# A change to a kernel

A Trainium2 kernel in raw Bass. Each change is traced through the code before it is run; then its result is given, and at the end why.

## The inputs

From the reference program:

~~~python
kernel_name = 'mk_dlrm_tower_d1_rec_r8_d5c9ba'
~~~

The reference program's inputs, by name, type and shape:

~~~text
dense_ctx: float32 [512, 16]
ids: int32 [512, 40]
tbl_0: float32 [1250, 32]
tbl_1: float32 [1250, 32]
tbl_2: float32 [12500, 32]
tbl_3: float32 [12500, 32]
tbl_4: float32 [1250, 32]
tbl_5: float32 [1000, 32]
tbl_6: float32 [12500, 32]
tbl_7: float32 [125000, 32]
tbl_8: float32 [1250, 32]
tbl_9: float32 [125000, 32]
tbl_10: float32 [1000, 32]
tbl_11: float32 [1000, 32]
tbl_12: float32 [1000, 32]
tbl_13: float32 [1000, 32]
tbl_14: float32 [12500, 32]
tbl_15: float32 [1000, 32]
tbl_16: float32 [125000, 32]
tbl_17: float32 [12500, 32]
tbl_18: float32 [12500, 32]
tbl_19: float32 [1000, 32]
tbl_20: float32 [125000, 32]
tbl_21: float32 [1250, 32]
tbl_22: float32 [125000, 32]
tbl_23: float32 [1000, 32]
tbl_24: float32 [1250, 32]
tbl_25: float32 [12500, 32]
tbl_26: float32 [1000, 32]
tbl_27: float32 [1250, 32]
tbl_28: float32 [125000, 32]
tbl_29: float32 [12500, 32]
tbl_30: float32 [12500, 32]
tbl_31: float32 [1250, 32]
tbl_32: float32 [1000, 32]
tbl_33: float32 [1250, 32]
tbl_34: float32 [1250, 32]
tbl_35: float32 [12500, 32]
tbl_36: float32 [1000, 32]
tbl_37: float32 [1250, 32]
tbl_38: float32 [12500, 32]
tbl_39: float32 [1000, 32]
W_top1: float32 [796, 512]
b_top1: float32 [512]
W_top2: float32 [512, 256]
b_top2: float32 [256]
W_top3: float32 [256, 1]
L0_rec_bilinear_matrices: float32 [780, 32, 32]
~~~

## The kernel

This version passes the check below.

~~~python
from contextlib import ExitStack
import numpy as np
import concourse.bass as bass
from concourse import mybir
F32 = mybir.dt.float32
F32R = mybir.dt.float32r
I32 = mybir.dt.int32
ALU = mybir.AluOpType
ACT = mybir.ActivationFunctionType
P = 128
D = 32
FB = P // D
B = 512
BT = B // P
F = 40
NK = F // FB
F_PAIRS = F * (F - 1) // 2
DENSE = 16
N1, N2 = 512, 256
M1, M2 = N1 // P, N2 // P
ROWS = [1250, 1250, 12500, 12500, 1250, 1000, 12500, 125000, 1250, 125000, 1000, 1000, 1000, 1000, 12500, 1000, 125000,
        12500, 12500, 1000, 125000, 1250, 125000, 1000, 1250, 12500, 1000, 1250, 125000, 12500, 12500, 1250, 1000, 1250,
        1250, 12500, 1000, 1250, 12500, 1000]
OH_BLOCKS = 2
OH_ROWS = 1000
OH_CHUNKS = 8
OH_P = OH_ROWS // OH_CHUNKS
OH_FIELDS = [f for f in range(F) if ROWS[f] == OH_ROWS][:FB * OH_BLOCKS]
ORDER = OH_FIELDS + [f for f in range(F) if f not in OH_FIELDS]
def tile_plan():
    tiles = []
    for k in range(NK):
        for s in range(FB):
            targets = list(range(k if s == 0 else k + 1))
            tiles += [(k, s, i) for i in (targets if s % 2 == 0 else targets[::-1])]
    return tiles
TILES = tile_plan()
NT = len(TILES)
NG = NT // 2
assert NT % 2 == 0
NBURST = -(-NT // FB)
BPC = D // FB
NC = -(-NBURST // BPC)
SLOTS = NK * (NK + 1) // 2
LAST_GROUP = {}
FIRST_TILE = {}
for _t, (_k, _s, _i) in enumerate(TILES):
    LAST_GROUP[_k, _s] = _t // 2
    FIRST_TILE.setdefault((_k, _s), _t)
E_RING, W_RING, WS_RING, PROD_RING, OH_RING = 4, 2, 5, 4, 8
XT_AFTER = {2: 0, 3: 1, 4: 4, 5: 6, 6: 8, 7: 9, 8: 8, 9: 8}
SEL_AFTER = {2: 2, 3: 3, 4: 6, 5: 8, 6: 10, 7: 11, 8: 10, 9: 10}
def step_plan():
    of_block = [[] for _ in range(NK)]
    for g in range(NG):
        of_block[TILES[2 * g + 1][0]].append(g)
    steps = []
    bursts = 0
    for k in range(NK):
        for step in ("transpose", "restack"):
            if (step, k) not in steps:
                steps.append((step, k))
        for n, g in enumerate(of_block[k]):
            steps.append(("group", g))
            while 2 * bursts + 1 <= g - 2:
                steps.append(("burst", bursts))
                bursts += 1
            if XT_AFTER.get(k + 1, NG) == n:
                steps.append(("transpose", k + 1))
            if SEL_AFTER.get(k + 1, NG) == n:
                steps.append(("restack", k + 1))
    steps += [("burst", m) for m in range(bursts, NBURST)]
    return steps
STEPS = step_plan()
def z_row(t, target):
    m = t // FB
    return P * (m // BPC) + D * (t % FB) + FB * (m % BPC) + target
def dlrm_tower(nc, ids, ids_t, tables, w_pairs, dense_t, w1, b1, w2, b2, w3, out):
    ctx = ExitStack()
    with ctx:
        def sb(name, shape, dt=F32):
            return ctx.enter_context(nc.sbuf_tensor(name, shape, dt))
        def sem(name):
            return ctx.enter_context(nc.semaphore(name))
        idx = sb("idx", [P, BT * F], I32)
        emb = sb("emb", [P, E_RING, BT, P])
        tbl_oh = sb("tbl_oh", [P, FB * OH_BLOCKS, OH_CHUNKS, D])
        ids_oh = sb("ids_oh", [P, FB, B], I32)
        ramp = sb("ramp", [P, OH_CHUNKS])
        hot = sb("hot", [P, OH_RING, B])
        x_part = sb("x_part", [P, 2, 2, B], F32R)
        sel = sb("sel", [P, 2, FB, P], F32R)
        xt = sb("xt", [P, NK, B])
        mov = sb("mov", [P, 2, FB, B], F32R)
        w_raw = sb("w_raw", [P, W_RING, NK * P])
        w_hi = sb("w_hi", [P, W_RING, NK * P], F32R)
        w_lo = sb("w_lo", [P, W_RING, NK * P], F32R)
        w_st = sb("w_st", [P, WS_RING, NK * P], F32R)
        prod = sb("prod", [P, PROD_RING, 2 * B])
        ones = sb("ones", [P, BPC * D])
        ident = sb("ident", [P, P])
        zt = sb("zt", [P, NC, B])
        dense_sb = sb("dense_sb", [DENSE, B])
        w1_sb = sb("w1_sb", [P, NC, N1])
        w1d_sb = sb("w1d_sb", [DENSE, N1])
        w2_sb = sb("w2_sb", [P, M1, N2])
        w3_sb = sb("w3_sb", [P, M2])
        b1_sb = sb("b1_sb", [P, M1])
        b2_sb = sb("b2_sb", [P, M2])
        h1 = prod[:, 0:2, :].rearrange("p r (h b) -> p (r h) b", b=B)
        h2 = prod[:, 2, :].rearrange("p (h b) -> p h b", b=B)
        y_sb = prod[0:1, 3, 0:B]
        ps_t = [ctx.enter_context(nc.psum_tensor(f"ps_t{n}", [P, 2 * B], F32)) for n in range(2)]
        ps_tr = [ctx.enter_context(nc.psum_tensor(f"ps_tr{n}", [P, B], F32)) for n in range(2)]
        ps_z = [ctx.enter_context(nc.psum_tensor(f"ps_z{n}", [P, B], F32)) for n in range(2)]
        ids_in = sem("ids_in")
        gathered = [sem(f"gathered{k}") for k in range(NK)]
        w_in = [sem(f"w_in{n}") for n in range(W_RING)]
        w_hi_made, w_lo_made = sem("w_hi_made"), sem("w_lo_made")
        restacked = [sem(f"restacked{n}") for n in range(WS_RING)]
        mlp_in = sem("mlp_in")
        ident_zero, ident_made = sem("ident_zero"), sem("ident_made")
        ones_zero, ones_made = sem("ones_zero"), sem("ones_made")
        sel_zero, sel_made, ramp_made = sem("sel_zero"), sem("sel_made"), sem("ramp_made")
        ids_oh_in = [sem(f"ids_oh_in{k}") for k in range(OH_BLOCKS)]
        tbl_in = [sem(f"tbl_in{k}") for k in range(OH_BLOCKS)]
        hot_made, hot_used = sem("hot_made"), sem("hot_used")
        x_hi_made, x_lo_made = sem("x_hi_made"), sem("x_lo_made")
        transposed = sem("transposed")
        moved = sem("moved")
        t_made = sem("t_made")
        multiplied = sem("multiplied")
        summed = sem("summed")
        z_moved = sem("z_moved")
        h1_made, h1_act, h1_dve = sem("h1_made"), sem("h1_act"), sem("h1_dve")
        h2_made, h2_act, h2_dve = sem("h2_made"), sem("h2_act"), sem("h2_dve")
        y_made, y_moved, y_out = sem("y_made"), sem("y_moved"), sem("y_out")
        block = ctx.enter_context(nc.Block())
        def slot0(k):
            return k * (k + 1) // 2
        @block.sync
        def _(sp):
            sp.dma_start(idx[:, :].rearrange("p (t f) -> p t f", t=BT),
                         ids.rearrange("(t p) f -> p t f", p=P)).then_inc(ids_in, 16)
            def load_weights(k):
                n = (k + 1) * P
                if k >= W_RING:
                    sp.wait_ge(w_hi_made, k - W_RING + 1)
                    sp.wait_ge(w_lo_made, k - W_RING + 1)
                sp.dma_start(w_raw[:, k % W_RING, 0:n],
                             w_pairs[:, slot0(k) * P:slot0(k) * P + n]).then_inc(w_in[k % W_RING], 16)
            for k in range(W_RING):
                load_weights(k)
                if k < OH_BLOCKS:
                    for s in range(FB):
                        sp.dma_start(tbl_oh[0:OH_P, FB * k + s, :, :],
                                     tables[ORDER[FB * k + s]].rearrange("(p c) d -> p c d", c=OH_CHUNKS)).then_inc(tbl_in[k], 16)
            for k in range(NK):
                n = (k + 1) * P
                for s in range(FB):
                    stage = FB * k + s
                    slot = stage % WS_RING
                    if s == 0:
                        sp.wait_ge(w_hi_made, k + 1)
                        sp.wait_ge(w_lo_made, k + 1)
                    if stage >= WS_RING:
                        before = divmod(stage - WS_RING, FB)
                        if before in LAST_GROUP:
                            sp.wait_ge(t_made, LAST_GROUP[before] + 1)
                        else:
                            sp.wait_ge(restacked[slot], 64)
                    for c in range(4):
                        part = w_hi if c < 2 else w_lo
                        sp.dma_start(w_st[c * D:(c + 1) * D, slot, 0:n].bitcast(F32),
                                     part[s * D:(s + 1) * D, k % W_RING, 0:n].bitcast(F32)).then_inc(restacked[slot], 16)
                if k + W_RING < NK:
                    load_weights(k + W_RING)
                if k == 0:
                    sp.dma_start(w1_sb[:, :, :], w1[0:NC * P, :].rearrange("(c p) n -> p c n", p=P)).then_inc(mlp_in, 16)
                    sp.dma_start(w1d_sb[:, :], w1[NC * P:NC * P + DENSE, :]).then_inc(mlp_in, 16)
                    sp.dma_start(dense_sb[:, :], dense_t).then_inc(mlp_in, 16)
                    sp.dma_start(w2_sb[:, :, :], w2.rearrange("(c p) n -> p c n", p=P)).then_inc(mlp_in, 16)
                    sp.dma_start(w3_sb[:, :], w3).then_inc(mlp_in, 16)
                    sp.dma_start(b1_sb[:, :], b1).then_inc(mlp_in, 16)
                    sp.dma_start(b2_sb[:, :], b2).then_inc(mlp_in, 16)
            sp.wait_ge(y_moved, 1)
            sp.dma_start(out.rearrange("b o -> o b"), y_sb[:, :]).then_inc(y_out, 16)
            sp.wait_ge(y_out, 16)
        MLP_LOADS = 7 * 16
        @block.gpsimd
        def _(pool):
            nc.gpsimd.memset(ident[:, :], 0.0).then_inc(ident_zero, 1)
            pool.wait_ge(ident_zero, 1)
            nc.gpsimd.affine_select(out=ident[:, :], in_=ident[:, :], compare_op=ALU.not_equal, fill=1.0,
                                    base=0, pattern=[[-1, P]], channel_multiplier=1).then_inc(ident_made, 1)
            nc.gpsimd.iota(ramp[:, :], pattern=[[1, OH_CHUNKS]], base=0, channel_multiplier=OH_CHUNKS,
                           allow_small_or_imprecise_dtypes=True).then_inc(ramp_made, 1)
            pool.wait_ge(ids_in, 16)
            for k in range(OH_BLOCKS, NK):
                if k >= OH_BLOCKS + E_RING:
                    pool.wait_ge(transposed, (FB + 1) * (k - E_RING) + 1)
                for u in range(FB):
                    field = ORDER[FB * k + u]
                    for t in range(BT):
                        at = t * F + field
                        nc.gpsimd.indirect_dma_start(
                            emb[:, k % E_RING, t, u * D:(u + 1) * D], None, tables[field],
                            bass.IndirectOffsetOnAxis(ap=idx[:, at:at + 1], axis=0)).then_inc(gathered[k], 16)
        GATHERED = FB * BT * 16
        @block.scalar
        def _(act):
            def split_weights(k):
                act.wait_ge(w_in[k % W_RING], 16 * (k // W_RING + 1))
                if k >= W_RING:
                    for stage in range(FB * (k - W_RING), FB * (k - W_RING + 1)):
                        act.wait_ge(restacked[stage % WS_RING], 64 * (stage // WS_RING + 1))
                n = (k + 1) * P
                nc.scalar.activation(w_hi[:, k % W_RING, 0:n], w_raw[:, k % W_RING, 0:n], ACT.Copy).then_inc(w_hi_made, 1)
            def load_ids(k):
                for s in range(FB):
                    at = ids_t[ORDER[FB * k + s]:ORDER[FB * k + s] + 1, :].broadcast_to([OH_P, B])
                    act.dma_start(ids_oh[0:OH_P, s, :], at).then_inc(ids_oh_in[k], 16)
            load_ids(0)
            for k in range(W_RING):
                split_weights(k)
            for what, k in STEPS:
                if what == "transpose":
                    if 1 <= k and k + 1 < NK:
                        split_weights(k + 1)
                    n = (FB + 1) * k
                    act.wait_ge(transposed, n + 1)
                    nc.scalar.activation(x_part[:, k % 2, 0, :], ps_tr[n % 2][:, :], ACT.Copy).then_inc(x_hi_made, 1)
                    nc.scalar.activation(xt[:, k, :], ps_tr[n % 2][:, :], ACT.Copy).then_inc(moved, 1)
                    if k + 1 < OH_BLOCKS:
                        act.wait_ge(hot_made, OH_CHUNKS * FB * (k + 1))
                        load_ids(k + 1)
                elif what == "restack":
                    for s in range(FB):
                        n = (FB + 1) * k + 1 + s
                        act.wait_ge(transposed, n + 1)
                        if (k - 2, s) in LAST_GROUP:
                            act.wait_ge(t_made, LAST_GROUP[k - 2, s] + 1)
                        nc.scalar.activation(mov[:, k % 2, s, :], ps_tr[n % 2][:, :], ACT.Copy).then_inc(moved, 1)
                elif what == "burst" and (k % BPC == BPC - 1 or k == NBURST - 1):
                    c = k // BPC
                    act.wait_ge(summed, k + 1)
                    nc.scalar.activation(zt[:, c, :], ps_z[c % 2][:, :], ACT.Copy).then_inc(z_moved, 1)
            act.wait_ge(mlp_in, MLP_LOADS)
            for m in range(0, M1, 2):
                act.wait_ge(h1_made, m + 1)
                nc.scalar.activation(h1[:, m, :], ps_t[m // 2][:, 0:B], ACT.Relu, bias=b1_sb[:, m:m + 1]).then_inc(h1_act, 1)
            act.wait_ge(h2_made, 1)
            nc.scalar.activation(h2[:, 0, :], ps_tr[0][:, :], ACT.Relu, bias=b2_sb[:, 0:1]).then_inc(h2_act, 1)
        @block.vector
        def _(dve):
            nc.vector.memset(ones[:, :], 0.0).then_inc(ones_zero, 1)
            dve.wait_ge(ones_zero, 1)
            nc.vector.memset(sel[:, :, :, :].bitcast(F32), 0.0).then_inc(sel_zero, 1)
            for g in range(FB):
                nc.vector.memset(ones[g * D:(g + 1) * D, g::D + FB], 1.0).then_inc(ones_made, 1)
            def split_weights(k):
                n = (k + 1) * P
                dve.wait_ge(w_hi_made, k + 1)
                if k >= W_RING:
                    for stage in range(FB * (k - W_RING), FB * (k - W_RING + 1)):
                        dve.wait_ge(restacked[stage % WS_RING], 64 * (stage // WS_RING + 1))
                nc.vector.tensor_tensor(w_lo[:, k % W_RING, 0:n], w_raw[:, k % W_RING, 0:n],
                                        w_hi[:, k % W_RING, 0:n].bitcast(F32), ALU.subtract).then_inc(w_lo_made, 1)
            dve.wait_ge(sel_zero, 1)
            dve.wait_ge(ident_made, 1)
            for part in range(2):
                for s in range(FB):
                    o = sel[:, part, s, :].rearrange("p (c a d) -> p c a d", c=2, a=2)[:, :, part, :]
                    nc.vector.tensor_copy(o, ident[:, s * D:(s + 1) * D].rearrange("p (c d) -> p c d", c=1)
                                          .broadcast_to([P, 2, D])).then_inc(sel_made, 1)
            for k in range(W_RING):
                split_weights(k)
            def one_hots(k):
                dve.wait_ge(ramp_made, 1)
                dve.wait_ge(ids_oh_in[k], FB * 16)
                for c in range(OH_CHUNKS):
                    for s in range(FB):
                        n = (k * OH_CHUNKS + c) * FB + s
                        if n >= OH_RING:
                            dve.wait_ge(hot_used, n - OH_RING + 1)
                        nc.vector.tensor_scalar(hot[0:OH_P, n % OH_RING, :], ids_oh[0:OH_P, s, :],
                                                ramp[0:OH_P, c:c + 1], None, ALU.is_equal).then_inc(hot_made, 1)
            for what, k in STEPS:
                if what == "transpose":
                    if k < OH_BLOCKS:
                        one_hots(k)
                    dve.wait_ge(x_hi_made, k + 1)
                    dve.wait_ge(moved, (FB + 1) * k + 1)
                    nc.vector.tensor_tensor(x_part[:, k % 2, 1, :], xt[:, k, :], x_part[:, k % 2, 0, :].bitcast(F32),
                                            ALU.subtract).then_inc(x_lo_made, 1)
                elif what == "restack":
                    if 1 <= k and k + 1 < NK:
                        split_weights(k + 1)
                elif what == "group":
                    g = k
                    (ka, _, ia), (kb, _, ib) = TILES[2 * g], TILES[2 * g + 1]
                    if g == 0 or kb != TILES[2 * g - 1][0]:
                        dve.wait_ge(moved, (FB + 1) * kb + 1)
                    dve.wait_ge(t_made, g + 1)
                    if g >= PROD_RING:
                        dve.wait_ge(summed, (g - PROD_RING) // 2 + 1)
                    t_in = ps_t[g % 2][:, :].rearrange("p (i b) -> p i b", i=2)
                    o = prod[:, g % PROD_RING, :].rearrange("p (i b) -> p i b", i=2)
                    if ia == ib:
                        x_in = xt[:, ia:ia + 1, :].broadcast_to([P, 2, B])
                    else:
                        x_in = xt[:, min(ia, ib):max(ia, ib) + 1, :]
                    nc.vector.tensor_tensor(o, t_in, x_in, ALU.mult).then_inc(multiplied, 1)
            dve.wait_ge(mlp_in, MLP_LOADS)
            for m in range(1, M1, 2):
                dve.wait_ge(h1_made, m + 1)
                nc.vector.tensor_scalar(h1[:, m, :], ps_t[m // 2][:, B:2 * B], b1_sb[:, m:m + 1], 0.0,
                                        ALU.add, ALU.max).then_inc(h1_dve, 1)
            dve.wait_ge(h2_made, 2)
            nc.vector.tensor_scalar(h2[:, 1, :], ps_tr[1][:, :], b2_sb[:, 1:2], 0.0,
                                    ALU.add, ALU.max).then_inc(h2_dve, 1)
            dve.wait_ge(y_made, 1)
            nc.vector.tensor_copy(y_sb[:, :], ps_z[0][0:1, :]).then_inc(y_moved, 1)
        @block.tensor
        def _(pe):
            pe.wait_ge(ident_made, 1)
            for what, k in STEPS:
                if what == "transpose":
                    n = (FB + 1) * k
                    if n >= 2:
                        pe.wait_ge(moved, n - 1)
                    if k < OH_BLOCKS:
                        pe.wait_ge(tbl_in[k], FB * 16)
                        for c in range(OH_CHUNKS):
                            for s in range(FB):
                                r = (k * OH_CHUNKS + c) * FB + s
                                pe.wait_ge(hot_made, r + 1)
                                last = nc.tensor.matmul(ps_tr[n % 2][s * D:(s + 1) * D, :], tbl_oh[0:OH_P, FB * k + s, c, :],
                                                        hot[0:OH_P, r % OH_RING, :], start=(c == 0), stop=(c == OH_CHUNKS - 1))
                                last.then_inc(hot_used, 1)
                        pe.wait_ge(hot_used, FB * OH_CHUNKS * (k + 1))
                        nc.tensor.nop().then_inc(transposed, 1)
                    else:
                        pe.wait_ge(gathered[k], GATHERED)
                        for t in range(BT):
                            last = nc.tensor.transpose(ps_tr[n % 2][:, t * P:(t + 1) * P], emb[:, k % E_RING, t, :], ident[:, :])
                        last.then_inc(transposed, 1)
                elif what == "restack":
                    pe.wait_ge(sel_made, 2 * FB)
                    pe.wait_ge(x_hi_made, k + 1)
                    pe.wait_ge(x_lo_made, k + 1)
                    for s in range(FB):
                        n = (FB + 1) * k + 1 + s
                        if n >= 2:
                            pe.wait_ge(moved, n - 1)
                        for part in range(2):
                            last = nc.tensor.matmul(ps_tr[n % 2][:, :], sel[:, part, s, :], x_part[:, k % 2, part, :],
                                                    start=(part == 0), stop=(part == 1))
                        last.then_inc(transposed, 1)
                elif what == "group":
                    g = k
                    if g >= 2:
                        pe.wait_ge(multiplied, g - 1)
                    (_, _, ia), (_, _, ib) = TILES[2 * g], TILES[2 * g + 1]
                    for t in (2 * g, 2 * g + 1):
                        kk, s, i = TILES[t]
                        stage = FB * kk + s
                        if t == FIRST_TILE[kk, s]:
                            pe.wait_ge(restacked[stage % WS_RING], 64 * (stage // WS_RING + 1))
                            pe.wait_ge(moved, (FB + 1) * kk + s + 2)
                        half = (t % 2) if ia <= ib else 1 - t % 2
                        last = nc.tensor.matmul(ps_t[g % 2][:, half * B:(half + 1) * B],
                                                w_st[:, stage % WS_RING, i * P:(i + 1) * P],
                                                mov[:, kk % 2, s, :], start=True, stop=True)
                    last.then_inc(t_made, 1)
                elif what == "burst":
                    m = k
                    if m == 0:
                        pe.wait_ge(ones_made, FB)
                    pe.wait_ge(multiplied, min(2 * m + 2, NG))
                    c, v = divmod(m, BPC)
                    if v == 0 and c >= 2:
                        pe.wait_ge(z_moved, c - 1)
                    for t in range(FB * m, min(FB * (m + 1), NT)):
                        q = t % FB
                        (_, _, ia), (_, _, ib) = TILES[t // 2 * 2], TILES[t // 2 * 2 + 1]
                        half = (t % 2) if ia <= ib else 1 - t % 2
                        last = nc.tensor.matmul(ps_z[c % 2][q * D:(q + 1) * D, :], ones[:, v * D:(v + 1) * D],
                                                prod[:, t // 2 % PROD_RING, half * B:(half + 1) * B],
                                                start=(v == 0), stop=(v == BPC - 1 or t + FB >= NT))
                    last.then_inc(summed, 1)
            pe.wait_ge(mlp_in, MLP_LOADS)
            pe.wait_ge(multiplied, NG)
            pe.wait_ge(z_moved, NC)
            for m in range(M1):
                o = ps_t[m // 2][:, (m % 2) * B:(m % 2 + 1) * B]
                nc.tensor.matmul(o, w1d_sb[:, m * P:(m + 1) * P], dense_sb[:, :], start=True, stop=False)
                for c in range(NC):
                    last = nc.tensor.matmul(o, w1_sb[:, c, m * P:(m + 1) * P], zt[:, c, :], start=False, stop=(c == NC - 1))
                last.then_inc(h1_made, 1)
            pe.wait_ge(moved, (FB + 1) * NK)
            pe.wait_ge(h1_act, M1 // 2)
            pe.wait_ge(h1_dve, M1 // 2)
            for m in range(M2):
                for c in range(M1):
                    last = nc.tensor.matmul(ps_tr[m][:, :], w2_sb[:, c, m * P:(m + 1) * P], h1[:, c, :],
                                            start=(c == 0), stop=(c == M1 - 1))
                last.then_inc(h2_made, 1)
            pe.wait_ge(h2_act, 1)
            pe.wait_ge(h2_dve, 1)
            for c in range(M2):
                last = nc.tensor.matmul(ps_z[0][0:1, :], w3_sb[:, c:c + 1], h2[:, c, :], start=(c == 0), stop=(c == M2 - 1))
            last.then_inc(y_made, 1)
def pair_index():
    i, j = np.triu_indices(F, k=1)
    at = np.zeros((F, F), np.int64)
    at[i, j] = np.arange(F_PAIRS)
    return at
def laid_out_weights(w):
    at = pair_index()
    o = np.zeros((FB, D, SLOTS, FB, D), w.dtype)
    for k in range(NK):
        for s in range(FB):
            src = ORDER[FB * k + s]
            for i in range(k + 1):
                for u in range(FB):
                    if FB * i + u < FB * k + s:
                        tgt = ORDER[FB * i + u]
                        m = w[at[tgt, src]].T if tgt < src else w[at[src, tgt]]
                        o[s, :, k * (k + 1) // 2 + i, u, :] = m
    return o.reshape(P, SLOTS * P)
def laid_out_w1(w1):
    at = pair_index()
    o = np.zeros((NC * P + DENSE, w1.shape[1]), w1.dtype)
    for t, (k, s, i) in enumerate(TILES):
        for u in range(FB):
            if FB * i + u < FB * k + s:
                a, b = sorted((ORDER[FB * i + u], ORDER[FB * k + s]))
                o[z_row(t, u)] = w1[at[a, b]]
    o[NC * P:] = w1[F_PAIRS:]
    return o
def kernel(**inputs):
    import concourse.bacc as bacc
    from concourse.bass_utils import run_bass_kernel_spmd
    a = {n: np.asarray(v) for n, v in inputs.items()}
    arrays = {
        "ids": a["ids"],
        "ids_t": np.ascontiguousarray(a["ids"].T),
        "w_pairs": laid_out_weights(a["L0_rec_bilinear_matrices"]),
        "dense_t": np.ascontiguousarray(a["dense_ctx"].T),
        "w1": laid_out_w1(a["W_top1"]),
        "b1": np.ascontiguousarray(a["b_top1"].reshape(M1, P).T),
        "w2": a["W_top2"],
        "b2": np.ascontiguousarray(a["b_top2"].reshape(M2, P).T),
        "w3": np.ascontiguousarray(a["W_top3"].reshape(M2, P).T),
    }
    for f in range(F):
        arrays[f"tbl_{f}"] = a[f"tbl_{f}"]
    nc = bacc.Bacc("TRN2", target_bir_lowering=False, num_devices=1)
    ap = {n: nc.dram_tensor(n, v.shape, mybir.dt.from_np(v.dtype), kind="ExternalInput").ap() for n, v in arrays.items()}
    out = nc.dram_tensor("y", (B, 1), F32, kind="ExternalOutput").ap()
    dlrm_tower(nc, ap["ids"], ap["ids_t"], [ap[f"tbl_{f}"] for f in range(F)], ap["w_pairs"], ap["dense_t"], ap["w1"], ap["b1"],
               ap["w2"], ap["b2"], ap["w3"], out)
    r = run_bass_kernel_spmd(nc, [arrays], core_ids=[0])
    return r.results[0]["y"]
~~~

## The check

Each version is built for the chip and then run in the instruction-level simulator with its race detector on. The run must end, and the outputs must be finite and agree with the reference within bounds. A version can fail by a data race, a semaphore race, a deadlock, NaN or inf, wrong values, a read of memory that it has not written, or a refusal by the build. The simulator fills memory that was never written with NaN and refuses most reads of bytes that still belong to an earlier tile.

## Change 1, to the kernel above

~~~diff
--- before.py
+++ after.py
@@ -21,12 +21,14 @@
 ROWS = [1250, 1250, 12500, 12500, 1250, 1000, 12500, 125000, 1250, 125000, 1000, 1000, 1000, 1000, 12500, 1000, 125000,
         12500, 12500, 1000, 125000, 1250, 125000, 1000, 1250, 12500, 1000, 1250, 125000, 12500, 12500, 1250, 1000, 1250,
         1250, 12500, 1000, 1250, 12500, 1000]
-OH_BLOCKS = 2
+OH_DVE, OH_ACT = 0, 2
+OH_BLOCKS = (OH_DVE, OH_ACT)
 OH_ROWS = 1000
 OH_CHUNKS = 8
 OH_P = OH_ROWS // OH_CHUNKS
-OH_FIELDS = [f for f in range(F) if ROWS[f] == OH_ROWS][:FB * OH_BLOCKS]
-ORDER = OH_FIELDS + [f for f in range(F) if f not in OH_FIELDS]
+OH_FIELDS = [f for f in range(F) if ROWS[f] == OH_ROWS][:FB * len(OH_BLOCKS)]
+OTHER_FIELDS = [f for f in range(F) if f not in OH_FIELDS]
+ORDER = OH_FIELDS[0:FB] + OTHER_FIELDS[0:FB] + OH_FIELDS[FB:] + OTHER_FIELDS[FB:]
 def tile_plan():
     tiles = []
     for k in range(NK):
@@ -47,31 +49,56 @@
 for _t, (_k, _s, _i) in enumerate(TILES):
     LAST_GROUP[_k, _s] = _t // 2
     FIRST_TILE.setdefault((_k, _s), _t)
-E_RING, W_RING, WS_RING, PROD_RING, OH_RING = 4, 2, 5, 4, 8
-XT_AFTER = {2: 0, 3: 1, 4: 4, 5: 6, 6: 8, 7: 9, 8: 8, 9: 8}
-SEL_AFTER = {2: 2, 3: 3, 4: 6, 5: 8, 6: 10, 7: 11, 8: 10, 9: 10}
+E_RING, W_RING, WS_RING, PROD_RING, OH_RING = 4, 2, 5, 4, 2
+XT_AFTER = {2: 3, 3: 1, 4: 4, 5: 6, 6: 8, 7: 9, 8: 8, 9: 8}
+SEL_AFTER = {2: 3, 3: 3, 4: 6, 5: 8, 6: 10, 7: 11, 8: 10, 9: 10}
+HOT_BEFORE = {("transpose", 0): 1, ("restack", 0): 1, ("transpose", 1): 1, ("restack", 1): 1, ("group", 1): 1,
+              ("group", 2): 1, ("group", 3): 1, ("group", 4): 1}
+EARLY = [((0, 1), 56, 5), ((2, 3), 88, 2)]
+LATE = (4, 5, 6)
 def step_plan():
     of_block = [[] for _ in range(NK)]
     for g in range(NG):
         of_block[TILES[2 * g + 1][0]].append(g)
+    early_after = {}
+    n = 0
+    for chunks, first, pitch in EARLY:
+        for j in range(len(chunks) * M1):
+            early_after.setdefault(first + pitch * j, []).append(n)
+            n += 1
     steps = []
     bursts = 0
     for k in range(NK):
         for step in ("transpose", "restack"):
             if (step, k) not in steps:
                 steps.append((step, k))
+        if k == 0:
+            steps.append(("transpose", 1))
         for n, g in enumerate(of_block[k]):
             steps.append(("group", g))
             while 2 * bursts + 1 <= g - 2:
                 steps.append(("burst", bursts))
                 bursts += 1
+            steps += [("layer 1", j) for j in early_after.get(g, [])]
             if XT_AFTER.get(k + 1, NG) == n:
                 steps.append(("transpose", k + 1))
             if SEL_AFTER.get(k + 1, NG) == n:
                 steps.append(("restack", k + 1))
     steps += [("burst", m) for m in range(bursts, NBURST)]
-    return steps
+    with_hot = []
+    c = 0
+    for step in steps:
+        for _ in range(HOT_BEFORE.get(step, 0)):
+            with_hot.append(("hot", c))
+            c += 1
+        with_hot.append(step)
+    assert c == OH_CHUNKS and with_hot.index(("hot", c - 1)) < with_hot.index(("transpose", OH_ACT))
+    return with_hot
 STEPS = step_plan()
+EARLY_MM = [(M1 * e + m, m, c, c == chunks[0], c == chunks[-1])
+            for e, (chunks, _, _) in enumerate(EARLY) for m in range(M1) for c in chunks]
+FREE = FB * (NBURST - (NC - 1) * BPC)
+DENSE_AT = [(0, FREE, 0, D - FREE), (1, FREE, D - FREE, DENSE - (D - FREE))]
 def z_row(t, target):
     m = t // FB
     return P * (m // BPC) + D * (t % FB) + FB * (m % BPC) + target
@@ -84,10 +111,18 @@
             return ctx.enter_context(nc.semaphore(name))
         idx = sb("idx", [P, BT * F], I32)
         emb = sb("emb", [P, E_RING, BT, P])
-        tbl_oh = sb("tbl_oh", [P, FB * OH_BLOCKS, OH_CHUNKS, D])
-        ids_oh = sb("ids_oh", [P, FB, B], I32)
+        tbl_oh = sb("tbl_oh", [P, 2 * FB, OH_CHUNKS, D])
         ramp = sb("ramp", [P, OH_CHUNKS])
-        hot = sb("hot", [P, OH_RING, B])
+        neg_ramp = sb("neg_ramp", [P, OH_CHUNKS])
+        hot_dve = sb("hot_dve", [P, OH_RING, FB, B])
+        late_w = sb("late_w", [P, NC * N1 + M1 * N2])
+        late_z = sb("late_z", [P, (NC + M1) * B])
+        hot_act = late_w[:, 0:OH_RING * FB * B].rearrange("p (r f b) -> p r f b", r=OH_RING, f=FB)
+        w1_sb = late_w[:, 0:NC * N1].rearrange("p (c n) -> p c n", c=NC)
+        w2_sb = late_w[:, NC * N1:NC * N1 + M1 * N2].rearrange("p (c n) -> p c n", c=M1)
+        ids_oh = late_z[:, 0:2 * FB * B].bitcast(I32).rearrange("p (k f b) -> p k f b", k=2, f=FB)
+        zt = late_z[:, 0:NC * B].rearrange("p (c b) -> p c b", c=NC)
+        h1_part = late_z[:, NC * B:(NC + M1) * B].rearrange("p (m b) -> p m b", m=M1)
         x_part = sb("x_part", [P, 2, 2, B], F32R)
         sel = sb("sel", [P, 2, FB, P], F32R)
         xt = sb("xt", [P, NK, B])
@@ -99,11 +134,8 @@
         prod = sb("prod", [P, PROD_RING, 2 * B])
         ones = sb("ones", [P, BPC * D])
         ident = sb("ident", [P, P])
-        zt = sb("zt", [P, NC, B])
         dense_sb = sb("dense_sb", [DENSE, B])
-        w1_sb = sb("w1_sb", [P, NC, N1])
-        w1d_sb = sb("w1d_sb", [DENSE, N1])
-        w2_sb = sb("w2_sb", [P, M1, N2])
+        put_dense = sb("put_dense", [DENSE, 2, D])
         w3_sb = sb("w3_sb", [P, M2])
         b1_sb = sb("b1_sb", [P, M1])
         b2_sb = sb("b2_sb", [P, M2])
@@ -112,7 +144,8 @@
         y_sb = prod[0:1, 3, 0:B]
         ps_t = [ctx.enter_context(nc.psum_tensor(f"ps_t{n}", [P, 2 * B], F32)) for n in range(2)]
         ps_tr = [ctx.enter_context(nc.psum_tensor(f"ps_tr{n}", [P, B], F32)) for n in range(2)]
-        ps_z = [ctx.enter_context(nc.psum_tensor(f"ps_z{n}", [P, B], F32)) for n in range(2)]
+        ps_z = ctx.enter_context(nc.psum_tensor("ps_z", [P, B], F32))
+        ps_h = ctx.enter_context(nc.psum_tensor("ps_h", [P, B], F32))
         ids_in = sem("ids_in")
         gathered = [sem(f"gathered{k}") for k in range(NK)]
         w_in = [sem(f"w_in{n}") for n in range(W_RING)]
@@ -121,10 +154,16 @@
         mlp_in = sem("mlp_in")
         ident_zero, ident_made = sem("ident_zero"), sem("ident_made")
         ones_zero, ones_made = sem("ones_zero"), sem("ones_made")
-        sel_zero, sel_made, ramp_made = sem("sel_zero"), sem("sel_made"), sem("ramp_made")
-        ids_oh_in = [sem(f"ids_oh_in{k}") for k in range(OH_BLOCKS)]
-        tbl_in = [sem(f"tbl_in{k}") for k in range(OH_BLOCKS)]
-        hot_made, hot_used = sem("hot_made"), sem("hot_used")
+        sel_zero, sel_made = sem("sel_zero"), sem("sel_made")
+        ramp_made, neg_ramp_made = sem("ramp_made"), sem("neg_ramp_made")
+        ids_oh_in = [sem(f"ids_oh_in{j}") for j in range(2)]
+        tbl_in = [sem(f"tbl_in{j}") for j in range(2)]
+        hot_made = [sem("hot_made_dve"), sem("hot_made_act")]
+        hot_used = [sem("hot_used_dve"), sem("hot_used_act")]
+        distance_made = sem("distance_made")
+        put_zero, put_made = sem("put_zero"), sem("put_made")
+        h1_early, h1_kept = sem("h1_early"), sem("h1_kept")
+        h1_added = sem("h1_added")
         x_hi_made, x_lo_made = sem("x_hi_made"), sem("x_lo_made")
         transposed = sem("transposed")
         moved = sem("moved")
@@ -132,7 +171,7 @@
         multiplied = sem("multiplied")
         summed = sem("summed")
         z_moved = sem("z_moved")
-        h1_made, h1_act, h1_dve = sem("h1_made"), sem("h1_act"), sem("h1_dve")
+        h1_made, h1_act = sem("h1_made"), sem("h1_act")
         h2_made, h2_act, h2_dve = sem("h2_made"), sem("h2_act"), sem("h2_dve")
         y_made, y_moved, y_out = sem("y_made"), sem("y_moved"), sem("y_out")
         block = ctx.enter_context(nc.Block())
@@ -151,10 +190,9 @@
                              w_pairs[:, slot0(k) * P:slot0(k) * P + n]).then_inc(w_in[k % W_RING], 16)
             for k in range(W_RING):
                 load_weights(k)
-                if k < OH_BLOCKS:
-                    for s in range(FB):
-                        sp.dma_start(tbl_oh[0:OH_P, FB * k + s, :, :],
-                                     tables[ORDER[FB * k + s]].rearrange("(p c) d -> p c d", c=OH_CHUNKS)).then_inc(tbl_in[k], 16)
+                for s in range(FB):
+                    sp.dma_start(tbl_oh[0:OH_P, FB * k + s, :, :],
+                                 tables[OH_FIELDS[FB * k + s]].rearrange("(p c) d -> p c d", c=OH_CHUNKS)).then_inc(tbl_in[k], 16)
             for k in range(NK):
                 n = (k + 1) * P
                 for s in range(FB):
@@ -175,18 +213,19 @@
                                      part[s * D:(s + 1) * D, k % W_RING, 0:n].bitcast(F32)).then_inc(restacked[slot], 16)
                 if k + W_RING < NK:
                     load_weights(k + W_RING)
-                if k == 0:
-                    sp.dma_start(w1_sb[:, :, :], w1[0:NC * P, :].rearrange("(c p) n -> p c n", p=P)).then_inc(mlp_in, 16)
-                    sp.dma_start(w1d_sb[:, :], w1[NC * P:NC * P + DENSE, :]).then_inc(mlp_in, 16)
+                if k == 3:
+                    sp.wait_ge(transposed, (FB + 1) * OH_ACT + 1)
+                    sp.dma_start(w1_sb, w1.rearrange("(c p) n -> p c n", p=P)).then_inc(mlp_in, 16)
+                    sp.dma_start(w2_sb, w2.rearrange("(c p) n -> p c n", p=P)).then_inc(mlp_in, 16)
                     sp.dma_start(dense_sb[:, :], dense_t).then_inc(mlp_in, 16)
-                    sp.dma_start(w2_sb[:, :, :], w2.rearrange("(c p) n -> p c n", p=P)).then_inc(mlp_in, 16)
                     sp.dma_start(w3_sb[:, :], w3).then_inc(mlp_in, 16)
                     sp.dma_start(b1_sb[:, :], b1).then_inc(mlp_in, 16)
                     sp.dma_start(b2_sb[:, :], b2).then_inc(mlp_in, 16)
             sp.wait_ge(y_moved, 1)
-            sp.dma_start(out.rearrange("b o -> o b"), y_sb[:, :]).then_inc(y_out, 16)
+            sp.dma_start(out.rearrange("b o -> o b"), y_sb).then_inc(y_out, 16)
             sp.wait_ge(y_out, 16)
-        MLP_LOADS = 7 * 16
+        MLP_LOADS = 6 * 16
+        looked_up = [k for k in range(NK) if k not in OH_BLOCKS]
         @block.gpsimd
         def _(pool):
             nc.gpsimd.memset(ident[:, :], 0.0).then_inc(ident_zero, 1)
@@ -196,15 +235,15 @@
             nc.gpsimd.iota(ramp[:, :], pattern=[[1, OH_CHUNKS]], base=0, channel_multiplier=OH_CHUNKS,
                            allow_small_or_imprecise_dtypes=True).then_inc(ramp_made, 1)
             pool.wait_ge(ids_in, 16)
-            for k in range(OH_BLOCKS, NK):
-                if k >= OH_BLOCKS + E_RING:
-                    pool.wait_ge(transposed, (FB + 1) * (k - E_RING) + 1)
+            for n, k in enumerate(looked_up):
+                if n >= E_RING:
+                    pool.wait_ge(transposed, (FB + 1) * looked_up[n - E_RING] + 1)
                 for u in range(FB):
                     field = ORDER[FB * k + u]
                     for t in range(BT):
                         at = t * F + field
                         nc.gpsimd.indirect_dma_start(
-                            emb[:, k % E_RING, t, u * D:(u + 1) * D], None, tables[field],
+                            emb[:, n % E_RING, t, u * D:(u + 1) * D], None, tables[field],
                             bass.IndirectOffsetOnAxis(ap=idx[:, at:at + 1], axis=0)).then_inc(gathered[k], 16)
         GATHERED = FB * BT * 16
         @block.scalar
@@ -216,24 +255,34 @@
                         act.wait_ge(restacked[stage % WS_RING], 64 * (stage // WS_RING + 1))
                 n = (k + 1) * P
                 nc.scalar.activation(w_hi[:, k % W_RING, 0:n], w_raw[:, k % W_RING, 0:n], ACT.Copy).then_inc(w_hi_made, 1)
-            def load_ids(k):
+            for j in range(2):
                 for s in range(FB):
-                    at = ids_t[ORDER[FB * k + s]:ORDER[FB * k + s] + 1, :].broadcast_to([OH_P, B])
-                    act.dma_start(ids_oh[0:OH_P, s, :], at).then_inc(ids_oh_in[k], 16)
-            load_ids(0)
+                    f = OH_FIELDS[FB * j + s]
+                    act.dma_start(ids_oh[0:OH_P, j, s, :], ids_t[f:f + 1, :].broadcast_to([OH_P, B])).then_inc(ids_oh_in[j], 16)
+            def one_hot(c):
+                if c == 0:
+                    act.wait_ge(neg_ramp_made, 1)
+                    act.wait_ge(ids_oh_in[1], FB * 16)
+                if c >= OH_RING:
+                    act.wait_ge(hot_used[1], c - OH_RING + 1)
+                o = hot_act[0:OH_P, c % OH_RING, :, :]
+                nc.scalar.activation(o, ids_oh[0:OH_P, 1, :, :], ACT.Abs, bias=neg_ramp[0:OH_P, c:c + 1]).then_inc(distance_made, 1)
+                act.wait_ge(distance_made, c + 1)
+                nc.scalar.activation(o, o, ACT.Relu, bias=1.0, scale=-1.0).then_inc(hot_made[1], 1)
             for k in range(W_RING):
                 split_weights(k)
+            one_hot(0)
             for what, k in STEPS:
+                if what == "hot" and k + 1 < OH_CHUNKS:
+                    one_hot(k + 1)
                 if what == "transpose":
                     if 1 <= k and k + 1 < NK:
                         split_weights(k + 1)
                     n = (FB + 1) * k
                     act.wait_ge(transposed, n + 1)
-                    nc.scalar.activation(x_part[:, k % 2, 0, :], ps_tr[n % 2][:, :], ACT.Copy).then_inc(x_hi_made, 1)
-                    nc.scalar.activation(xt[:, k, :], ps_tr[n % 2][:, :], ACT.Copy).then_inc(moved, 1)
-                    if k + 1 < OH_BLOCKS:
-                        act.wait_ge(hot_made, OH_CHUNKS * FB * (k + 1))
-                        load_ids(k + 1)
+                    src = ps_h if k == OH_ACT else ps_tr[n % 2]
+                    nc.scalar.activation(x_part[:, k % 2, 0, :], src[:, :], ACT.Copy).then_inc(x_hi_made, 1)
+                    nc.scalar.activation(xt[:, k, :], src[:, :], ACT.Copy).then_inc(moved, 1)
                 elif what == "restack":
                     for s in range(FB):
                         n = (FB + 1) * k + 1 + s
@@ -244,11 +293,15 @@
                 elif what == "burst" and (k % BPC == BPC - 1 or k == NBURST - 1):
                     c = k // BPC
                     act.wait_ge(summed, k + 1)
-                    nc.scalar.activation(zt[:, c, :], ps_z[c % 2][:, :], ACT.Copy).then_inc(z_moved, 1)
-            act.wait_ge(mlp_in, MLP_LOADS)
-            for m in range(0, M1, 2):
-                act.wait_ge(h1_made, m + 1)
-                nc.scalar.activation(h1[:, m, :], ps_t[m // 2][:, 0:B], ACT.Relu, bias=b1_sb[:, m:m + 1]).then_inc(h1_act, 1)
+                    nc.scalar.activation(zt[:, c, :], ps_z[:, :], ACT.Copy).then_inc(z_moved, 1)
+                elif what == "layer 1" and EARLY_MM[k][4] and EARLY_MM[k][0] < M1:
+                    unit = EARLY_MM[k][0]
+                    act.wait_ge(mlp_in, MLP_LOADS)
+                    act.wait_ge(h1_early, unit + 1)
+                    nc.scalar.activation(h1_part[:, unit, :], ps_h[:, :], ACT.Identity, bias=b1_sb[:, unit:unit + 1]).then_inc(h1_kept, 1)
+            for m in range(M1):
+                act.wait_ge(h1_added, m + 1)
+                nc.scalar.activation(h1[:, m, :], h1_part[:, m, :], ACT.Relu).then_inc(h1_act, 1)
             act.wait_ge(h2_made, 1)
             nc.scalar.activation(h2[:, 0, :], ps_tr[0][:, :], ACT.Relu, bias=b2_sb[:, 0:1]).then_inc(h2_act, 1)
         @block.vector
@@ -256,6 +309,7 @@
             nc.vector.memset(ones[:, :], 0.0).then_inc(ones_zero, 1)
             dve.wait_ge(ones_zero, 1)
             nc.vector.memset(sel[:, :, :, :].bitcast(F32), 0.0).then_inc(sel_zero, 1)
+            nc.vector.memset(put_dense[:, :, :], 0.0).then_inc(put_zero, 1)
             for g in range(FB):
                 nc.vector.memset(ones[g * D:(g + 1) * D, g::D + FB], 1.0).then_inc(ones_made, 1)
             def split_weights(k):
@@ -266,8 +320,13 @@
                         dve.wait_ge(restacked[stage % WS_RING], 64 * (stage // WS_RING + 1))
                 nc.vector.tensor_tensor(w_lo[:, k % W_RING, 0:n], w_raw[:, k % W_RING, 0:n],
                                         w_hi[:, k % W_RING, 0:n].bitcast(F32), ALU.subtract).then_inc(w_lo_made, 1)
+            dve.wait_ge(ramp_made, 1)
+            nc.vector.tensor_scalar(neg_ramp[:, :], ramp[:, :], -1.0, None, ALU.mult).then_inc(neg_ramp_made, 1)
+            dve.wait_ge(put_zero, 1)
             dve.wait_ge(sel_zero, 1)
             dve.wait_ge(ident_made, 1)
+            for q, row, first, n in DENSE_AT:
+                nc.vector.tensor_copy(put_dense[:, q, row:row + n], ident[0:DENSE, first:first + n]).then_inc(put_made, 1)
             for part in range(2):
                 for s in range(FB):
                     o = sel[:, part, s, :].rearrange("p (c a d) -> p c a d", c=2, a=2)[:, :, part, :]
@@ -275,20 +334,17 @@
                                           .broadcast_to([P, 2, D])).then_inc(sel_made, 1)
             for k in range(W_RING):
                 split_weights(k)
-            def one_hots(k):
-                dve.wait_ge(ramp_made, 1)
-                dve.wait_ge(ids_oh_in[k], FB * 16)
+            def one_hots():
+                dve.wait_ge(ids_oh_in[0], FB * 16)
                 for c in range(OH_CHUNKS):
-                    for s in range(FB):
-                        n = (k * OH_CHUNKS + c) * FB + s
-                        if n >= OH_RING:
-                            dve.wait_ge(hot_used, n - OH_RING + 1)
-                        nc.vector.tensor_scalar(hot[0:OH_P, n % OH_RING, :], ids_oh[0:OH_P, s, :],
-                                                ramp[0:OH_P, c:c + 1], None, ALU.is_equal).then_inc(hot_made, 1)
+                    if c >= OH_RING:
+                        dve.wait_ge(hot_used[0], c - OH_RING + 1)
+                    nc.vector.tensor_scalar(hot_dve[0:OH_P, c % OH_RING, :, :], ids_oh[0:OH_P, 0, :, :],
+                                            ramp[0:OH_P, c:c + 1], None, ALU.is_equal).then_inc(hot_made[0], 1)
             for what, k in STEPS:
                 if what == "transpose":
-                    if k < OH_BLOCKS:
-                        one_hots(k)
+                    if k == OH_DVE:
+                        one_hots()
                     dve.wait_ge(x_hi_made, k + 1)
                     dve.wait_ge(moved, (FB + 1) * k + 1)
                     nc.vector.tensor_tensor(x_part[:, k % 2, 1, :], xt[:, k, :], x_part[:, k % 2, 0, :].bitcast(F32),
@@ -311,39 +367,51 @@
                     else:
                         x_in = xt[:, min(ia, ib):max(ia, ib) + 1, :]
                     nc.vector.tensor_tensor(o, t_in, x_in, ALU.mult).then_inc(multiplied, 1)
+                elif what == "layer 1" and EARLY_MM[k][4] and EARLY_MM[k][0] >= M1:
+                    unit, m = EARLY_MM[k][:2]
+                    dve.wait_ge(h1_early, unit + 1)
+                    dve.wait_ge(h1_kept, unit + 1 - M1)
+                    nc.vector.tensor_tensor(h1_part[:, m, :], ps_h[:, :], h1_part[:, m, :], ALU.add).then_inc(h1_kept, 1)
+            dve.wait_ge(h1_kept, M1 * len(EARLY))
+            for m in range(M1):
+                dve.wait_ge(h1_made, m + 1)
+                nc.vector.tensor_tensor(h1_part[:, m, :], ps_t[m // 2][:, m % 2 * B:(m % 2 + 1) * B], h1_part[:, m, :],
+                                        ALU.add).then_inc(h1_added, 1)
             dve.wait_ge(mlp_in, MLP_LOADS)
-            for m in range(1, M1, 2):
-                dve.wait_ge(h1_made, m + 1)
-                nc.vector.tensor_scalar(h1[:, m, :], ps_t[m // 2][:, B:2 * B], b1_sb[:, m:m + 1], 0.0,
-                                        ALU.add, ALU.max).then_inc(h1_dve, 1)
             dve.wait_ge(h2_made, 2)
             nc.vector.tensor_scalar(h2[:, 1, :], ps_tr[1][:, :], b2_sb[:, 1:2], 0.0,
                                     ALU.add, ALU.max).then_inc(h2_dve, 1)
             dve.wait_ge(y_made, 1)
-            nc.vector.tensor_copy(y_sb[:, :], ps_z[0][0:1, :]).then_inc(y_moved, 1)
+            nc.vector.tensor_copy(y_sb, ps_z[0:1, :]).then_inc(y_moved, 1)
         @block.tensor
         def _(pe):
             pe.wait_ge(ident_made, 1)
             for what, k in STEPS:
-                if what == "transpose":
+                def one_hot_products(j, c, bank):
+                    hot = (hot_dve, hot_act)[j]
+                    if c == 0:
+                        pe.wait_ge(tbl_in[j], FB * 16)
+                    pe.wait_ge(hot_made[j], c + 1)
+                    for s in range(FB):
+                        last = nc.tensor.matmul(bank[s * D:(s + 1) * D, :], tbl_oh[0:OH_P, FB * j + s, c, :],
+                                                hot[0:OH_P, c % OH_RING, s, :], start=(c == 0), stop=(c == OH_CHUNKS - 1))
+                    last.then_inc(hot_used[j] if c < OH_CHUNKS - 1 else transposed, 1)
+                if what == "hot":
+                    if k == OH_CHUNKS - 1:
+                        assert ("restack", OH_ACT - 1) in STEPS[:STEPS.index(("hot", k))]
+                    one_hot_products(1, k, ps_h)
+                elif what == "transpose":
                     n = (FB + 1) * k
                     if n >= 2:
                         pe.wait_ge(moved, n - 1)
-                    if k < OH_BLOCKS:
-                        pe.wait_ge(tbl_in[k], FB * 16)
+                    if k == OH_DVE:
                         for c in range(OH_CHUNKS):
-                            for s in range(FB):
-                                r = (k * OH_CHUNKS + c) * FB + s
-                                pe.wait_ge(hot_made, r + 1)
-                                last = nc.tensor.matmul(ps_tr[n % 2][s * D:(s + 1) * D, :], tbl_oh[0:OH_P, FB * k + s, c, :],
-                                                        hot[0:OH_P, r % OH_RING, :], start=(c == 0), stop=(c == OH_CHUNKS - 1))
-                                last.then_inc(hot_used, 1)
-                        pe.wait_ge(hot_used, FB * OH_CHUNKS * (k + 1))
-                        nc.tensor.nop().then_inc(transposed, 1)
-                    else:
+                            one_hot_products(0, c, ps_tr[n % 2])
+                    elif k != OH_ACT:
                         pe.wait_ge(gathered[k], GATHERED)
                         for t in range(BT):
-                            last = nc.tensor.transpose(ps_tr[n % 2][:, t * P:(t + 1) * P], emb[:, k % E_RING, t, :], ident[:, :])
+                            last = nc.tensor.transpose(ps_tr[n % 2][:, t * P:(t + 1) * P],
+                                                       emb[:, looked_up.index(k) % E_RING, t, :], ident[:, :])
                         last.then_inc(transposed, 1)
                 elif what == "restack":
                     pe.wait_ge(sel_made, 2 * FB)
@@ -379,28 +447,43 @@
                         pe.wait_ge(ones_made, FB)
                     pe.wait_ge(multiplied, min(2 * m + 2, NG))
                     c, v = divmod(m, BPC)
-                    if v == 0 and c >= 2:
-                        pe.wait_ge(z_moved, c - 1)
+                    if v == 0 and c >= 1:
+                        pe.wait_ge(z_moved, c)
+                    if v == 0 and c == NC - 1:
+                        pe.wait_ge(put_made, len(DENSE_AT))
+                        pe.wait_ge(mlp_in, MLP_LOADS)
+                        for q, _, _, _ in DENSE_AT:
+                            nc.tensor.matmul(ps_z[q * D:(q + 1) * D, :], put_dense[:, q, :], dense_sb[:, :], start=True, stop=False)
                     for t in range(FB * m, min(FB * (m + 1), NT)):
                         q = t % FB
                         (_, _, ia), (_, _, ib) = TILES[t // 2 * 2], TILES[t // 2 * 2 + 1]
                         half = (t % 2) if ia <= ib else 1 - t % 2
-                        last = nc.tensor.matmul(ps_z[c % 2][q * D:(q + 1) * D, :], ones[:, v * D:(v + 1) * D],
+                        first = v == 0 and not (c == NC - 1 and q < len(DENSE_AT))
+                        last = nc.tensor.matmul(ps_z[q * D:(q + 1) * D, :], ones[:, v * D:(v + 1) * D],
                                                 prod[:, t // 2 % PROD_RING, half * B:(half + 1) * B],
-                                                start=(v == 0), stop=(v == BPC - 1 or t + FB >= NT))
+                                                start=first, stop=(v == BPC - 1 or t + FB >= NT))
                     last.then_inc(summed, 1)
+                elif what == "layer 1":
+                    unit, m, c, first, is_last = EARLY_MM[k]
+                    if first:
+                        pe.wait_ge(mlp_in, MLP_LOADS)
+                        pe.wait_ge(z_moved, c + 2)
+                        if unit >= 1:
+                            pe.wait_ge(h1_kept, unit)
+                    last = nc.tensor.matmul(ps_h[:, :], w1_sb[:, c, m * P:(m + 1) * P], zt[:, c, :], start=first, stop=is_last)
+                    if is_last:
+                        last.then_inc(h1_early, 1)
             pe.wait_ge(mlp_in, MLP_LOADS)
             pe.wait_ge(multiplied, NG)
-            pe.wait_ge(z_moved, NC)
-            for m in range(M1):
-                o = ps_t[m // 2][:, (m % 2) * B:(m % 2 + 1) * B]
-                nc.tensor.matmul(o, w1d_sb[:, m * P:(m + 1) * P], dense_sb[:, :], start=True, stop=False)
-                for c in range(NC):
-                    last = nc.tensor.matmul(o, w1_sb[:, c, m * P:(m + 1) * P], zt[:, c, :], start=False, stop=(c == NC - 1))
-                last.then_inc(h1_made, 1)
+            for c in LATE:
+                pe.wait_ge(z_moved, c + 1)
+                for m in range(M1):
+                    last = nc.tensor.matmul(ps_t[m // 2][:, m % 2 * B:(m % 2 + 1) * B], w1_sb[:, c, m * P:(m + 1) * P], zt[:, c, :],
+                                            start=(c == LATE[0]), stop=(c == LATE[-1]))
+                    if c == LATE[-1]:
+                        last.then_inc(h1_made, 1)
             pe.wait_ge(moved, (FB + 1) * NK)
-            pe.wait_ge(h1_act, M1 // 2)
-            pe.wait_ge(h1_dve, M1 // 2)
+            pe.wait_ge(h1_act, M1)
             for m in range(M2):
                 for c in range(M1):
                     last = nc.tensor.matmul(ps_tr[m][:, :], w2_sb[:, c, m * P:(m + 1) * P], h1[:, c, :],
@@ -409,7 +492,7 @@
             pe.wait_ge(h2_act, 1)
             pe.wait_ge(h2_dve, 1)
             for c in range(M2):
-                last = nc.tensor.matmul(ps_z[0][0:1, :], w3_sb[:, c:c + 1], h2[:, c, :], start=(c == 0), stop=(c == M2 - 1))
+                last = nc.tensor.matmul(ps_z[0:1, :], w3_sb[:, c:c + 1], h2[:, c, :], start=(c == 0), stop=(c == M2 - 1))
             last.then_inc(y_made, 1)
 def pair_index():
     i, j = np.triu_indices(F, k=1)
@@ -431,13 +514,15 @@
     return o.reshape(P, SLOTS * P)
 def laid_out_w1(w1):
     at = pair_index()
-    o = np.zeros((NC * P + DENSE, w1.shape[1]), w1.dtype)
+    o = np.zeros((NC * P, w1.shape[1]), w1.dtype)
     for t, (k, s, i) in enumerate(TILES):
         for u in range(FB):
             if FB * i + u < FB * k + s:
                 a, b = sorted((ORDER[FB * i + u], ORDER[FB * k + s]))
                 o[z_row(t, u)] = w1[at[a, b]]
-    o[NC * P:] = w1[F_PAIRS:]
+    for q, row, first, n in DENSE_AT:
+        at_row = (NC - 1) * P + q * D + row
+        o[at_row:at_row + n] = w1[F_PAIRS + first:F_PAIRS + first + n]
     return o
 def kernel(**inputs):
     import concourse.bacc as bacc
~~~

### Trace

1. Hunks in order.
 - Constants: blocks 0 (DVE) and 2 (ACT) are one-hot. `ORDER` is reshuffled and `OH_RING` becomes 2.
 - Plan: `XT_AFTER[2]`=`SEL_AFTER[2]`=3, transpose 1 moves before group 0, and "hot" and "layer 1" steps enter from `HOT_BEFORE` and `EARLY`. `EARLY_MM` and `DENSE_AT` are new.
 - SBUF: `late_w` holds `hot_act` under `w1_sb`/`w2_sb`; `late_z` holds `ids_oh` under `zt`/`h1_part`. New are `hot_dve`, `neg_ramp` and `put_dense`.
 - PSUM: `ps_z` becomes one bank and `ps_h` is new.
 - Semaphores: pairs `hot_made`/`hot_used`; `distance_made`, `put_*`, `h1_early`, `h1_kept`, `h1_added`; `h1_dve` goes.
 - SP: MLP loads move to k==3 behind `transposed`. Pool: `looked_up` ring.
 - ACT: `one_hot`, `ps_h` source, `h1_part` copies. DVE: `neg_ramp`, `put_dense`, batched one-hots, adds.
 - PE: `one_hot_products`, dense insertion, early layer 1, late layer 1 over chunks 4..6.

2. Constants by hand. Block k has k + 3(k+1) = 4k+3 tiles, so NT = 210, NG = 105, NBURST = 53, BPC = 8, NC = 7. FREE = 4*(53-48) = 20, so `DENSE_AT` = [(0,20,0,12),(1,20,12,4)]. The last chunk's pair rows per quadrant are 4*v + target with v ≤ 4, so 0..19. Dense rows 20..31 and 20..23 are free, and `laid_out_w1` uses the same rows. The values agree.

3. Space. Removed: ids_oh 8192, hot 16384, zt 14336, w1 14336, w1d 2048, w2 4096, which is 59392 bytes. Added: hot_dve 16384, late_w 18432, late_z 22528, put_dense 256, neg_ramp 32, which is 57632. The footprint shrinks. PSUM is 4 + 2 + 1 + 1 = 8 banks, which fits exactly.

4. Does the start of the plan hang together? Block 0 has group 0 and block 1 has groups 1..4. Steps: hot 0, transpose 0, hot 1, restack 0, hot 2, transpose 1, group 0, hot 3, restack 1, hot 4, group 1, and so on to hot 7, group 4, then transpose 2 and restack 2. Hot 7's last matmul increments `transposed` to 11 after restack 1 took it to 10. ACT's transpose 2 waits for `n + 1` = 11 and reads `ps_h`. The numbering stays consistent.

5. Can the one-hot rings lock? ACT makes chunk k+1 at hot k and waits `hot_used[1]` ≥ k. For chunk 7 that is 6, and PE's hots 0..5 precede it. DVE's chunk 7 waits `hot_used[0]` ≥ 6, met by PE inside transpose 0. `one_hot(0)` comes after the initial splits, which need only `w_in`. These waits are all reachable.

6. Could early transpose 1 (n=5) overwrite `ps_tr[1]`? PE waits `moved` ≥ 4, which covers n=3, the last user of that bank. ACT's `split_weights(2)` before it needs restacks of stages 0..3 and `load_weights(2)`; SP reaches both after `w_hi_made` 1 and `w_lo_made` 1. Neither depends on group 0.

7. Aliases. `hot_act` covers 4096 words of `late_w`, reaching into w2. SP waits `transposed` ≥ 11, incremented by the last matmul that reads `hot_act`; the Trainium skill's TensorE page says matmuls complete in program order. `ids_oh` lies under `zt` and `h1_part[:,0]`. The first `zt` write waits `summed` ≥ 8, which descends from `multiplied` and so from DVE's one-hots; ACT's own one-hot reads ended with `hot_made[1]` and fed PE. Both aliases are ordered.

8. Pool ring: `looked_up` = [1,3,4,5,6,7,8,9]. At n=4 (k=5) the wait is for 5*1+1 = 6; at n=5 it is 16. The slot index is the same on PE. The SP wait at k==3 is already implied by stage 15's `t_made` wait on block 2, so no cycle appears there.

9. `ps_z` with one bank: chunk c's first burst waits `z_moved` ≥ c; ACT's copy of chunk c-1 sits at burst 8c-1 in STEPS, before it. At c = 6 PE also waits `put_made` 2 and `mlp_in` 96, both already produced. Each dense matmul starts its quadrant and q 0, 1 continue with start False.

10. Early layer 1. `early_after.setdefault(first + pitch * j, []).append(n)` with `range(len(chunks) * M1)` = 8 trips each:
 - first entry, n = 0..7: groups 56, 61, 66, 71, 76, 81, 86, 91;
 - second entry, n = 8..15: groups 88, 90, 92, 94, 96, 98, 100, 102.
 `EARLY_MM` in order: 0,1 = unit 0 (c 0,1); 2,3 = unit 1; 4,5 = unit 2; 6,7 = unit 3; 8,9 = unit 4 (m 0, c 2,3). First trip, n=0 after group 56: `z_moved` ≥ 2 is needed, and bursts through 26 are emitted, three chunks; fine. n=2 needs `h1_kept` ≥ 1, given by ACT after n=1. n=6 after group 86 needs 3, from units 0..2.

11. Is n order kept in STEPS? Groups rise, so `steps += [("layer 1", j) for j in early_after.get(g, [])]` emits n=6 after group 86, n=8 after group 88, n=9 after group 90, and n=7 only after group 91. The two entries overlap, and n=8 precedes n=7.

12. What does PE do at n=8? `unit, m, c, first, is_last` = 4, 0, 2, True, False. It runs `pe.wait_ge(z_moved, c + 2)` = 4: bursts through 42 are emitted by group 88 and chunk 4 ended at burst 39, so this passes. Then `pe.wait_ge(h1_kept, unit)` = 4. Producers of `h1_kept` are ACT for units 0..3 and DVE for units 4..7. Units 0..2 give 3. Unit 3's increment needs `act.wait_ge(h1_early, unit + 1)` = 4; n=1, 3 and 5 give three, and the fourth `h1_early` would come from n=9, in the plan ahead of n=7, the matmul with `is_last` for unit 3. PE would issue n=9 after group 90 and n=7 after group 91, both behind its own blocked wait. DVE's unit 4 increment needs `h1_early` 5 and `h1_kept` 1, also behind it.

13. Can anything else raise `h1_kept`? No other line increments it. PE stops at 3 against 4; ACT and DVE then starve on `transposed`, `t_made` or `h1_early`, and SP finally on `y_moved`. The final `dve.wait_ge(h1_kept, M1 * len(EARLY))` is never met.

14. Remaining places. ACT one-hot: Abs(id - (8p+c)), then Relu(1 - d), gives 1 only at distance 0; the in-place step waits `distance_made`. Operands are SBUF to SBUF. The immediate bias 1.0 is described as legal by the ScalarE page. Late layer 1 opens four groups in four separate banks, so no start clears another.

15. Weighing: the wait cycle on PE at the ninth early matmul is fixed by the static plan and holds on every schedule. Nothing before it showed a race, bad read or build refusal. The forecast is a hang after group 88.

Verdict before the run: it deadlocks (chance of passing: 3 in 100).

### Result

The version deadlocked.

~~~text
DeadlockException: Deadlock detected!
simulate(): machine quiescent with 37 timeline(s) still parked — deadlock:
  core 0 I-1376: parked on SemWait { wait: SyncWait { sync_type: semaphore, id: 147, ant_name: Some("t_made"), wait_mode: sem_ge_imm, wait_value: Some(90), wait_reg: None }, receive_overhead_ns: 11 }
  core 0 I-2311: parked on SemWait { wait: SyncWait { sync_type: semaphore, id: 141, ant_name: Some("h1_kept"), wait_mode: sem_ge_imm, wait_value: Some(4), wait_reg: None }, receive_overhead_ns: 29 }
  core 0 I-2481: parked on SemWait { wait: SyncWait { sync_type: semaphore, id: 96, ant_name: Some("barrier_Pool_Activation_PE_DVE_SP_gather"), wait_mode: sem_ge_imm, wait_value: Some(4), wait_reg: None }, receive_overhead_ns: 8 }
[cut]
~~~

## Trying a fix

Steps 11 and 12 found this. `t_made` 90 is DVE's wait for group 89; `h1_kept` 4 is PE's for unit 4, emitted after group 88. Unit 3's closing matmul stands after group 91. `EARLY`'s pitch of 5 is the slip; starting the second entry at 92 would pass group 104.

~~~diff
--- before.py
+++ after.py
@@ -55,5 +55,5 @@
 HOT_BEFORE = {("transpose", 0): 1, ("restack", 0): 1, ("transpose", 1): 1, ("restack", 1): 1, ("group", 1): 1,
               ("group", 2): 1, ("group", 3): 1, ("group", 4): 1}
-EARLY = [((0, 1), 56, 5), ((2, 3), 88, 2)]
+EARLY = [((0, 1), 56, 4), ((2, 3), 88, 2)]
 LATE = (4, 5, 6)
 def step_plan():
~~~

The first entry now falls after groups 56, 60, ..., 84, so n = 0..15 rise in plan order and units 0..3 can give `h1_kept` 4 before group 88 is passed. Chunks 0 and 1 end at burst 15, long before group 56, and the second entry still ends at 102. No memory is added. The remaining risk is a fault in the final layers that the hang hid; their banks, aliases and counts look ordered. Chance of passing: 88 in 100.

The patched version passed the check.

The run confirms that rising order removes the hang and that the final layers, which the hang hid, pass; the patched version was not run on a chip. It cures the fault and adds no wait. It gives up only some spacing: units 0 to 3 close earlier in the plan. Starting the first entry at 52 with pitch 5, ending at 87, would also keep the order; no run tested it.

## Why change 1 failed

The rule comes from the code: a wait must not precede, on its own queue, the instruction its producer depends on. Before the change layer 1 ran after all of STEPS, in one loop over m, so no unit could overtake another.

By the code a chip would hang as well (not run). The wait itself is needed, since n=8 has start=True on `ps_h` while unit 3 is half summed there.

The trace in hindsight. Steps 10 to 12 decided it: the two lists of groups were written out, the inversion of n=7 and n=8 seen, and the wait set against the increments that can arrive. One slip is in step 15: "at the ninth early matmul" holds only for the index n=8; in issue order it is the eighth, because n=7 has not been issued. A second slip is in step 8: in `looked_up` the index n=4 is k=6, not k=5, though the wait for 6 is right. The list in step 13 is also too wide: every increment of `transposed` stands before group 85 in the plan, so nothing waits on it at the hang. ACT waits there on `h1_early` 4 and DVE on `t_made` 90. The patched version keeps the aliases, the single `ps_z` bank, the one-hot rings and the dense insertion, and the check found no fault in them, as steps 3 to 9 and 14 expected. No second fault showed.

To carry over. When a static plan merges several start-and-pitch schedules for units that share one accumulator bank and one counting semaphore, write out all the positions and check that the unit index never goes backwards on the issuing queue. Where the ranges overlap, the opening wait of a later unit can block the closing matmul of the earlier one.
